# A change to a kernel

A Trainium2 kernel in raw Bass. Each change is traced through the code before it is run; then its result is given, and at the end why.

## The inputs

From the reference program:

~~~python
kernel_name = 'mk_seq_preln_d1_jaxref_r4_335a24'
~~~

The reference program's inputs, by name, type and shape:

~~~text
L0_attn_x: float32 [8, 1024, 256]
L0_attn_ln_g: float32 [256]
L0_attn_ln_b: float32 [256]
L0_attn_W_in: float32 [1024, 256]
L0_attn_conv_w: float32 [512, 4]
L0_attn_conv_b: float32 [512]
L0_attn_W_xp: float32 [48, 512]
L0_attn_W_dt: float32 [512, 16]
L0_attn_b_dt: float32 [512]
L0_attn_A_log: float32 [512, 16]
L0_attn_D: float32 [512]
L0_attn_W_out: float32 [256, 512]
L0_ffn_router_w: float32 [256, 8]
L0_ffn_router_b: float32 [8]
L0_ffn_we_gate: float32 [8, 256, 256]
L0_ffn_we_up: float32 [8, 256, 256]
L0_ffn_we_down: float32 [8, 256, 256]
~~~

## The kernel

This version passes the check below. Parts that the changes do not touch are left out, as marked.

~~~python
from contextlib import ExitStack
import numpy as np
import concourse.bass as bass
from concourse import mybir
F32 = mybir.dt.float32
U32 = mybir.dt.uint32
ALU = mybir.AluOpType
ACT = mybir.ActivationFunctionType
AX_X = mybir.AxisListType.X
P = 128
BATCH, SEQ, DM = 8, 1024, 256
DI, NS, TAPS, RANK = 512, 16, 4, 16
NE = 8
T = 512
NQ = BATCH * SEQ // T
QT = T // P
DC = DM // P
CC = DI // P
R = 4
G = NS // R
J = P // 32
UN = CC * G
EPS = 1e-5
CAP = NQ * T + P
ZERO_PAGE = NE * CAP
ROWS = ZERO_PAGE + P
RW = DM + 2
NOWHERE = 4.0 * NQ * T
LAST = 3 * NE - 2
NTH = 16
# ... lines 31 to 37 stand in the diff
class Batch:
    def __init__(self, q, before):
        self.q, self.b = q, q % 3
        self.ready = UN * (q + 1)
        self.nk = LAST if q == NQ - 1 else 2 * QT if q > 0 else 1
        self.tiles = before.tiles + before.nk if before else 0
        rows = [(k, t) for k in range(2) for t in range(QT)]
        a_slot = 2 if q >= NQ - 2 else 2
        self.scatter = {row: self.ready + SCATTER + n // a_slot for n, row in enumerate(rows)}
        self.swap = self.scatter[0, QT - 1]
        if q == NQ - 1:
            first = max(self.ready + TAIL_AT, before.at[-1] + 1)
            self.at = [first + k for k in range(self.nk)]
        elif q == NQ - 2:
            self.at = [self.ready + k for k in [18, 19, 21, 23, 24, 25, 26, 30]]
        else:
            self.at = [self.ready + k for k in TILE_AT[2 * QT - self.nk:]]
ALL = []
for q in range(NQ):
    ALL.append(Batch(q, ALL[-1] if ALL else None))
TILES = 2 * QT * NQ + NE - 1
assert ALL[-1].tiles + ALL[-1].nk == TILES
NT, NK = QT * NQ, LAST
BEGINS = {}
for g in ALL:
    for k in range(g.nk):
        assert g.at[k] not in BEGINS and g.at[k] > max(BEGINS, default=-99)
        BEGINS[g.at[k]] = g, k
TOTAL_SLOTS = ALL[-1].at[-1] + 9
def scattered(s):
    return [(g.q, k, t) for g in ALL for (k, t), at in g.scatter.items() if at == s]
def tiles_in(s, late=None):
# ... lines 70 to 98 stand in the diff
    return listed(MAKES, MAKES0, s, place)
def taken_in(s, place):
    return listed(TAKES, TAKES0, s, place)
TURNED, DOWN = [], []
for s in range(FIRST, TOTAL_SLOTS):
    for _ in tiles_in(s - 3, False):
        DOWN.append((s, len(TURNED)))
    for _ in tiles_in(s, False):
        TURNED.append((s, len(DOWN)))
RESULTS_BEFORE = [sum(d[0] < s for d in DOWN) for s, _ in TURNED]
TOKENS_BEFORE = [n for _, n in DOWN]
TOKENS_WITH = [sum(t[0] <= s for t in TURNED) for s, _ in DOWN]
LATE = len(TURNED)
RING = [item for s in range(FIRST, TOTAL_SLOTS) for place in range(5) for item in made_in(s, place)]
MADE = {item: k + 1 for k, item in enumerate(RING)}
TAKEN = {item: k + 1 for k, item in enumerate(RING)}
FIVE = sum(q == 0 and name[0] in "XUWPZ" or name == "D0" and q == 0 for q, name in RING)
assert all(q == 0 for q, _ in RING[:FIVE])
BANK = {item: k % 5 if k < FIVE else 0 for k, item in enumerate(RING)}
BEFORE = {}
for k, item in enumerate(RING):
    BEFORE[item] = next((o for o in reversed(RING[max(0, k - 5):k]) if BANK[o] == BANK[item]), None)
MADE_ALL, TAKEN_ALL = {}, {}
for q, name in RING:
    MADE_ALL[q, name[0]] = MADE[q, name]
    TAKEN_ALL[q, name[0]] = TAKEN[q, name]
def mamba_moe(nc, x, w_in, w_xp, w_dt, w_out, w_moe, chan, a_log, ln_gb, r_w, r_b, consts, out):
    with ExitStack() as ctx:
        def sb(name, shape, dt=F32):
            return ctx.enter_context(nc.sbuf_tensor(name, shape, dt))
        def ps(name, shape):
# ... lines 130 to 133 left out
        def lies(at, *shape):
            n, names = int(np.prod(shape)), "abcd"[:len(shape)]
            flat = arena[:, at:at + n]
# ... lines 137 to 140 left out
        d_conv = lies(2048, CC, TAPS, P)
        xnT = lies(4096, DC, T)
        ubuf = lies(5120, 2, T + TAPS - 1)
        dtb = lies(6150, 2, T)
        dtub = lies(7174, 2, T)
# ... lines 146 to 152 left out
        w_xp_s = sb("w_xp_s", [P, CC, RANK + 2 * NS])
        w_out_s = sb("w_out_s", [P, CC, DM])
        chan_s = sb("chan_s", [P, CC, TAPS + 3])
        a_s = sb("a_s", [P, UN, J])
        ln_s = sb("ln_s", [P, 2, DC])
        rw_s = sb("rw_s", [P, DC, NE])
        rb_s = sb("rb_s", [P, NE])
        const_s = sb("const_s", [P, 2 * P + 32 + 2 * NE + NT + NK])
        ident = const_s[:, 0:P]
        sumsel = const_s[:, P:P + 32]
        before = const_s[:, P + 32:2 * P + 32]
        ones = const_s[:, 2 * P + 32 + NE:2 * P + 33 + NE].to_broadcast([P, P])
        iota = const_s[:, 2 * P + 32:2 * P + 32 + NE]
        ones_e = const_s[:, 2 * P + 32 + NE:2 * P + 33 + NE]
        AT = 2 * P + 32 + 2 * NE
        rows_k = const_s[:, AT:AT + NT]
        iota_k = const_s[:, AT + NT:AT + NT + NK]
        lane = sb("lane", [P, 2])
        token = sb("token", [P, NT])
        nhalf = sb("nhalf", [P, QT])
        eps = sb("eps", [P, QT])
        one = sb("one", [P, QT])
        share = sb("share", [P, QT])
        mshare = sb("mshare", [P, QT])
        zero3 = sb("zero3", [P, TAPS - 1])
        d_skip = sb("d_skip", [P, CC, P])
        w_e = sb("w_e", [P, 2, DC * 2 * DM + 2 * DM])
        xs = sb("xs", [P, 3, QT, DM])
        xn_t = sb("xn_t", [P, QT * DM])
        xn = xn_t[:, :].rearrange("p (i d) -> p i d", d=DM)
        xfT = xn_t[:, :].rearrange("p (c t) -> p c t", t=T)
        total = sb("total", [P, 2, QT])
        square = sb("square", [P, 2, QT])
        rst = sb("rst", [P, 2, QT, 13])
# ... lines 187 to 193 stand in the diff
        xf = sb("xf", [P, 2, QT, RW])
        lg = sb("lg", [P, QT, NE])
        mx = sb("mx", [P, QT, 8])
        ix = sb("ix", [P, QT, 8], U32)
        gap = sb("gap", [P, QT, 2])
        wv = sb("wv", [P, 2, QT])
        hot = sb("hot", [P, 2, QT, NE])
        r5 = sb("r5", [P, QT + 2, NE])
        row2 = sb("row2", [P, 2, QT, NE])
        posf = sb("posf", [P, 2, QT])
        pos = sb("pos", [P, 2, 2, QT], U32)
        count_e = sb("count_e", [P, NE + 1])
        upto = sb("upto", [P, NE + 1])
        some = sb("some", [P, NE + 1])
        taken = sb("taken", [P, NE])
# ... lines 209 to 216 stand in the diff
        tb = sb("tb", [P, 3, LAST], U32)
        te_pad = sb("te_pad", [P, NE], U32)
        xt = sb("xt", [P, NX, RW])
        xT = sb("xT", [P, 2, DC, P])
        yt = sb("yt", [P, NY, DM])
        th = sb("th", [P, 2, DC, P])
        hT = sb("hT", [P, 2, DC, P])
        hT2 = b_bc[:, 0:2, 0:DM].rearrange("p b (c t) -> p b c t", t=P)
        nothing = sz[:, 0, 0, 0:RW]
        dA = ps("dA", [P, J, T])
        yps = ps("yps", [P, T])
        ring = ps("ring", [P, T])
        p_a = ps("p_a", [P, 2 * DM])
        p_g = ps("p_g", [P, 4, P])
        bc_d = nc.dram_tensor("bc_d", (2 * NS, T), F32, kind="Internal").ap()
        dt_d = nc.dram_tensor("dt_d", (2, 2, CC, P, T), F32, kind="Internal").ap()
        sorted_x = nc.dram_tensor("sorted_x", (ROWS, RW), F32, kind="Internal").ap()
        s_w = sem("s_w")
        s_w2 = sem("s_w2")
        s_init = sem("s_init")
        s_diag = sem("s_diag")
        s_a = sem("s_a")
        s_x = [sem(f"s_x{i}") for i in range(3)]
        s_tot = sem("s_tot")
        s_mean = [sem(f"s_mean{k}") for k in range(2)]
        s_sq = [sem(f"s_sq{k}") for k in range(2)]
        s_pow = [sem(f"s_pow{k}") for k in range(2)]
        s_rs = [sem(f"s_rs{k}") for k in range(2)]
        s_xs = sem("s_xs")
        s_xn = sem("s_xn")
        s_ring = sem("s_ring")
        s_ract = sem("s_ract")
# ... lines 249 to 252 left out
        s_dt = sem("s_dt")
        s_e = sem("s_e")
        s_s = sem("s_s")
        s_one = sem("s_one")
        s_l = sem("s_l")
        s_t = sem("s_t")
        s_sp = sem("s_sp")
        s_sub = sem("s_sub")
# ... lines 261 to 290 left out
        s_xt = [sem(f"s_xt{i}") for i in range(NX)]
# ... lines 292 to 315 left out
        def wait(eng, s, value):
            if value > 0:
                eng.wait_ge(s, value)
# ... lines 319 to 333 left out
        def _(sp):
# ... lines 335 to 337 left out
                             (chan_s[:], chan), (w_in_s[:], w_in)):
                sp.dma_start(dst, src).then_inc(s_w, 16)
            for dst, src in ((w_xp_s, w_xp), (w_dt_s, w_dt), (a_s, a_log), (w_out_s, w_out), (rw_s, r_w), (rb_s, r_b)):
                sp.dma_start(dst[:], src).then_inc(s_w2, 16)
            sp.dma_start(xs[:, 1], x_v[1]).then_inc(s_x[1], 16)
            def load_x(q):
                wait(sp, s_x2w, 16 * (q - 2))
                wait(sp, s_xf, q - 2)
                sp.dma_start(xs[:, q % 3], x_v[q]).then_inc(s_x[q % 3], 16)
            def store_bc(q):
                wait(sp, s_ract, TAKEN[q, "P0"])
                for g in range(G):
                    wait(sp, s_b[g], 64 * q)
                    wait(sp, s_c[g], 64 * q)
                sp.dma_start(bc_d, xd[RANK:RANK + 2 * NS, :]).then_inc(s_bcw, 16)
            def load_b(q, g):
                wait(sp, s_bcw, 16 * q + 16)
                wait(sp, s_dbu, UN * q - G + g + 1)
                for r in range(R):
                    src = bc_d[R * g + r:R * g + r + 1, :].to_broadcast([32, T])
                    sp.dma_start(b_bc[32 * r:32 * r + 32, g, :], src).then_inc(s_b[g], 16)
            def load_c(q, g):
                used = UN * q - G + g + 1
                wait(sp, s_bcw, 16 * q + 16)
                wait(sp, s_m2, used)
                wait(sp, s_hp, used)
                if q % 2 == 1:
                    sp.wait_ge(s_last, UN * (q // 2) + UN - G + g + 1)
                for r in range(R):
                    src = bc_d[NS + R * g + r:NS + R * g + r + 1, :].to_broadcast([32, T])
                    sp.dma_start(c_bc[32 * r:32 * r + 32, g, :], src).then_inc(s_c[g], 16)
# ... lines 369 to 375 stand in the diff
                used = G * (CC * q + c - 1)
                sp.wait_ge(s_dtw[c % 2], 32 * (2 * q + c // 2 + 1))
                wait(sp, s_exp, J * used)
                wait(sp, s_dbu, used)
                for k, (dst, s) in enumerate(((rep_dt, s_rdt), (rep_dtu, s_rdtu))):
                    src = dt_d[q % 2, k, c].rearrange("(j d) t -> d j t", j=J)
                    for r in part:
                        sp.dma_start(dst[32 * r:32 * r + 32, c % 2], src).then_inc(s[c % 2], 16)
            def store_x2(q):
                wait(sp, s_ract, TAKEN_ALL[q, "O"])
                sp.dma_start(out_v[q], xs[:, q % 3]).then_inc(s_x2w, 16)
            def tile_row(eng, g, k):
                return eng.value_load(tb[0:1, g.b, k:k + 1], min_val=0, max_val=ZERO_PAGE)
            def load_tile(g, k):
                v = g.tiles + k
                if k == 0:
                    scattered_all(sp, 0, g.q)
                    scattered_all(sp, 1, g.q)
                    sp.wait_ge(s_te, g.q + 1)
                    if g.q == NQ - 1:
                        sp.wait_ge(s_zero, 16 * (NE + 1))
                wait(sp, s_add, 16 * (v - NX + 1))
                at = tile_row(sp, g, k)
                sp.dma_start(xt[:, v % NX, :], sorted_x[bass.ds(at, P), :]).then_inc(s_xt[v % NX], 16)
            chosen = {}
            def load_expert(g, k):
                v = g.tiles + k
                sp.wait_ge(s_te, g.q + 1)
                e = chosen[v] = sp.value_load(te[0:1, g.b, k:k + 1], min_val=0, max_val=NE - 1)
                wait(sp, s_tg, v - 1)
                sp.dma_start(w_e[:, v % 2, 0:DC * 2 * DM],
                             w_moe[bass.ds(e, 1), :, 0:DC * 2 * DM].rearrange("a p n -> p (a n)")).then_inc(s_wgu[v % 2], 16)
            def load_down(g, k):
                v = g.tiles + k
                e = chosen.pop(v)
                wait(sp, s_td, v - 1)
                sp.dma_start(w_e[:, v % 2, DC * 2 * DM:DC * 3 * DM],
                             w_moe[bass.ds(e, 1), :, DC * 2 * DM:DC * 3 * DM].rearrange("a p n -> p (a n)")).then_inc(s_wdn[v % 2], 16)
            def no_tokens(e):
                sp.wait_ge(s_none, 2)
                if e < NE:
                    sp.wait_ge(s_pad, 1)
                    at = sp.value_load(te_pad[0:1, e:e + 1], min_val=0, max_val=ZERO_PAGE - T - P)
                    dst, n = sorted_x[bass.ds(at, T + P), :].rearrange("(k p) d -> p k d", p=P), (T + P) // P
                else:
                    dst, n = sorted_x[ZERO_PAGE:ROWS, :].rearrange("(k p) d -> p k d", p=P), 1
                sp.dma_start(dst, nothing.unsqueeze(1).to_broadcast([P, n, RW])).then_inc(s_zero, 16)
            def load_late(e):
                if e < 4:
                    sp.wait_ge(s_ring, max(MADE_ALL[NQ - 1, kind] for kind in "ZW"))
                elif e < 6:
                    sp.wait_ge(s_ring, MADE_ALL[NQ - 1, "D"])
                    sp.wait_ge(s_bcw, 16 * NQ)
                    for i in range(2):
                        sp.wait_ge(s_dtw[i], 64 * NQ)
                else:
                    sp.wait_ge(s_exp, J * (UN * NQ - G))
                    sp.wait_ge(s_dbu, UN * NQ - G)
                sp.dma_start(arena[:, 6 * DM * e:6 * DM * (e + 1)], w_moe[e]).then_inc(s_wall, 16)
            sp.wait_ge(s_init, 11)
            sp.wait_ge(s_w2, 96)
# ... lines 437 to 443 stand in the diff
                if n == 4 and 0 <= q - 1 < NQ:
                    store_x2(q - 1)
                if n == 4 and 2 <= q + 2 < NQ:
                    load_x(q + 2)
                for g, k in tiles_in(s - 1, False):
                    load_down(g, k)
                for g, k in tiles_in(s + 1):
                    load_tile(g, k)
                if q >= 0 and front and n >= 12:
                    load_b(q + 1, n - 12)
                if s == -12:
                    for g in range(G):
                        load_b(0, g)
                if q == NQ - 1 and n in (4, 5, 6, 7, 9, 10, 13, 14):
                    load_late((4, 5, 6, 7, 9, 10, 13, 14).index(n))
                if 0 <= q < NQ and n in (0, 4, 8):
                    load_rep(q, n // G + 1, (0, 1))
                if q >= 0 and front and n == 12 or s == -9:
                    load_rep(q + 1, 0, (0, 1))
                if 0 <= q < NQ and n - 1 in (0, 4, 8):
                    load_rep(q, (n - 1) // G + 1, (2, 3))
                if q >= 0 and front and n - 1 == 12 or s == -9:
                    load_rep(q + 1, 0, (2, 3))
                if n == 0 and 0 <= q < NQ:
                    load_c(q, G - 1)
                if front and n >= 13:
                    load_c(q + 1, n - 13)
                for g, k in tiles_in(s + 1, False):
                    load_expert(g, k)
                if q == NQ - 1:
                    for e, at in enumerate((11, 11, 12, 12, 13, 13, 14, 14, 15)):
                        if n == at:
# ... lines 476 to 479 left out
        def _(pe):
# ... lines 481 to 487 left out
            def in_proj(q, ch):
                name = f"U{ch}" if ch < CC else f"Z{ch - CC}"
                pe.wait_ge(s_ract, TAKEN_ALL[q, "X"])
# ... lines 491 to 493 left out
            def conv(q, c):
                if q == 0:
                    pe.wait_ge(s_diag, (TAPS + 1) * (c + 1))
                pe.wait_ge(s_ract, TAKEN[q, f"U{c}"])
# ... lines 498 to 500 left out
            def x_proj(q):
# ... lines 502 to 504 left out
                for c in range(CC):
                    last = pe.matmul(bank(q, "P0")[0:RANK + 2 * NS, :], w_xp_s[:, c, :], uc[:, q % 2, c, :], start=c == 0, stop=c == CC - 1)
                last.then_inc(s_ring, 1)
            def dt_proj(q, c):
                pe.wait_ge(s_ract, TAKEN[q, "P0"])
                pe.matmul(bank(q, f"D{c}"), w_dt_s[:, c * P:(c + 1) * P], xd[:], start=True, stop=True).then_inc(s_ring, 1)
            def out_proj(q, a):
                pe.wait_ge(s_yg, CC * (q + 1))
                pe.wait_ge(s_xs, q + 1)
                for i in range(2 * a, 2 * a + 2):
                    for c in range(CC):
# ... lines 516 to 524 left out
            def router(q):
                pe.wait_ge(s_ract, TAKEN_ALL[q, "F"])
# ... lines 527 to 548 left out
            def make(item):
                last = BEFORE[item]
                if last:
                    pe.wait_ge(s_ract, TAKEN[last])
# ... lines 553 to 557 left out
                if kind == "Z":
                    in_proj(q, CC + c)
# ... lines 560 to 563 left out
                if kind == "D":
# ... lines 565 to 573 left out
            def weigh(u):
# ... lines 575 to 578 left out
                if g == 0:
                    wait(pe, s_yg, CC * q + c)
                    pe.matmul(yps[:], d_skip[:, c, :], uc[:, q % 2, c, :], start=True, stop=False, skip_group_check=True)
# ... lines 582 to 597 left out
            def tile_transpose(g, k):
                v = g.tiles + k
                pe.wait_ge(s_xt[v % NX], 16 * (v // NX + 1))
                wait(pe, s_xv, v)
                wait(pe, s_yv, RESULTS_BEFORE[v])
                for c in range(DC):
                    last = pe.transpose(p_a[:, c * P:(c + 1) * P], xt[:, v % NX, c * P:(c + 1) * P], ident)
# ... lines 605 to 615 left out
            def late_transpose(g, k):
                v = g.tiles + k
                pe.wait_ge(s_xt[v % NX], 16 * (v // NX + 1))
# ... lines 619 to 622 left out
                for c in range(DC):
                    last = pe.transpose(dA[:, 2 + v % 2, c * P:(c + 1) * P], xt[:, v % NX, c * P:(c + 1) * P], ident)
                last.then_inc(s_ta, 1)
            expert = {}
            def late_gate_up(g, k):
# ... lines 628 to 631 left out
                if v == LATE:
                    pe.wait_ge(s_yg, CC * NQ)
# ... lines 634 to 683 left out
        def _(act):
            act.wait_ge(s_w, 80)
            act.wait_ge(s_init, 11)
            def decay_rates():
                act.wait_ge(s_w2, 96)
                act.activation(a_s[:], a_s[:], ACT.Exp).then_inc(s_a, 1)
                act.wait_ge(s_a, 1)
                act.activation(a_s[:], a_s[:], ACT.Copy, scale=-1.0).then_inc(s_a, 1)
                act.wait_ge(s_a, 2)
            def diagonals(c):
                for k in range(TAPS):
                    act.activation(d_conv[:, c, k, :], ident, ACT.Copy, scale=chan_s[:, c, k:k + 1]).then_inc(s_diag, 1)
                act.activation(d_skip[:, c, :], ident, ACT.Copy, scale=chan_s[:, c, TAPS + 2:TAPS + 3]).then_inc(s_diag, 1)
# ... lines 697 to 712 left out
            def squares(k, q):
# ... lines 714 to 717 left out
                for i in range(QT):
                    last = act.activation(unread[:, i, 0:DM], xs[:, q % 3, i, :], ACT.Square, bias=rst[:, k, i, 11:12], accum_out=square[:, k, i:i + 1])
                last.then_inc(s_sq[k], 1)
            def norm_x(q):
                act.wait_ge(s_rs[0], q + 1)
                for i in range(QT):
                    last = act.activation(xn[:, i, :], xs[:, q % 3, i, :], ACT.Identity, scale=rst[:, 0, i, 5:6], bias=rst[:, 0, i, 7:8])
                last.then_inc(s_xn, 1)
                act.wait_ge(s_xn, q + 1)
                for i in range(QT):
                    last = act.activation(xs[:, q % 3, i, :], xs[:, q % 3, i, :], ACT.Identity, scale=rst[:, 0, i, 8:9], bias=rst[:, 0, i, 9:10])
                last.then_inc(s_xs, 1)
            def norm_x2(q):
                act.wait_ge(s_rs[1], q + 1)
                for i in range(QT):
                    last = act.activation(xf[:, q % 2, i, 0:DM], xs[:, q % 3, i, :], ACT.Identity, scale=rst[:, 1, i, 1:2], bias=rst[:, 1, i, 3:4])
                last.then_inc(s_xf, 1)
                act.wait_ge(s_tables, 5)
                act.activation(xf[:, q % 2, :, DM + 1].bitcast(U32), token[:, QT * q:QT * q + QT], ACT.Copy).then_inc(s_token, 1)
            def take_u(q, c):
                v = CC * q + c
                if v >= 2:
                    act.wait_ge(s_ring, MADE[(v - 2) // CC, f"W{(v - 2) % CC}"])
                head = zero3[:] if q % 2 == 0 else halo[:, c, :]
                act.activation(ubuf[:, c % 2, 0:TAPS - 1], head, ACT.Copy).then_inc(s_halo, 1)
                act.wait_ge(s_halo, v + 1)
                if q % 2 == 0:
                    act.activation(halo[:, c, :], bank(q, f"U{c}")[:, T - TAPS + 1:T], ACT.Copy)
                act.activation(ubuf[:, c % 2, TAPS - 1:], bank(q, f"U{c}"), ACT.Copy).then_inc(s_ract, 1)
            def take_conv(q, c):
                wait(act, s_yg, CC * (q - 2) + c + 1)
                act.activation(uc[:, q % 2, c, :], bank(q, f"W{c}"), ACT.Identity, bias=chan_s[:, c, TAPS:TAPS + 1]).then_inc(s_ract, 1)
            def take_z(q, c):
                if q >= 2:
                    act.wait_ge(s_ring, MADE_ALL[q - 2, "O"])
                act.activation(sz[:, q % 2, c, :], bank(q, f"Z{c}"), ACT.Copy).then_inc(s_ract, 1)
            def take_xd(q):
                wait(act, s_bcw, 16 * q)
                n = RANK + 2 * NS
                act.activation(xd[0:n, :], bank(q, "P0")[0:n, :], ACT.Copy).then_inc(s_ract, 1)
            def take_dt(q, c):
                wait(act, s_dtw[c % 2], 32 * (2 * q + c // 2))
# ... lines 760 to 776 stand in the diff
            def silu_z(q):
                act.wait_ge(s_ract, TAKEN_ALL[q, "Z"])
                act.activation(sz[:, q % 2], sz[:, q % 2], ACT.Silu).then_inc(s_sz, 1)
            def take(item):
                q, name = item
                if name == "SU":
                    return silu_u(q)
                if name == "SZ":
                    return silu_z(q)
                if name[0] == "E":
                    return exp_abs(q, int(name[1]))
                if name[0] == "L":
                    return log_one(q, int(name[1]))
                act.wait_ge(s_ring, MADE[item])
                kind, c = name[0], int(name[1])
                if kind == "X":
                    if q >= 1:
                        act.wait_ge(s_ring, MADE_ALL[q - 1, "Z"])
                    act.activation(xnT[:, c, :], bank(*item), ACT.Identity,
                                   scale=ln_s[:, 0, c:c + 1], bias=ln_s[:, 1, c:c + 1]).then_inc(s_ract, 1)
                if kind == "U":
                    take_u(q, c)
                if kind == "W":
                    take_conv(q, c)
                if kind == "Z":
                    take_z(q, c)
                if kind == "P":
                    take_xd(q)
                if kind == "D":
                    take_dt(q, c)
                if kind == "O":
# ... lines 808 to 811 left out
                    last.then_inc(s_ract, 1)
                if kind == "F":
                    if q + 2 < NQ:
                        act.wait_ge(s_ring, MADE_ALL[q + 2, "X"])
                    act.activation(xfT[:, c, :], ring[:], ACT.Copy).then_inc(s_ract, 1)
                if kind == "R":
                    wait(act, s_lg, LG * q)
                    act.activation(lg[:], ring[:, 0:QT * NE].rearrange("p (i e) -> p i e", e=NE), ACT.Copy).then_inc(s_ract, 1)
                if kind == "K":
                    wait(act, s_state, q)
                    act.activation(r5[:], ring[:, 0:(QT + 2) * NE].rearrange("p (i e) -> p i e", e=NE), ACT.Copy).then_inc(s_ract, 1)
            def decay(u, j):
# ... lines 824 to 826 left out
                if u == 0:
                    act.wait_ge(s_ract, TAKEN[RING[FIVE - 1]])
# ... lines 829 to 831 left out
                act.activation(dA[:, j, :], rep_dt[:, c % 2, j, :], ACT.Exp, scale=a_s[:, n, j:j + 1]).then_inc(s_exp, 1)
# ... lines 833 to 838 left out
            def keep3(u):
# ... lines 840 to 845 left out
                act.activation(hs[:, u % 3, 3, T - 1:T], carry[:, n, 3:4], ACT.Copy, scale=c_bc[:, n % G, T - 1:T]).then_inc(s_last, 1)
            def gap_exp(q):
                act.wait_ge(s_gap, q + 1)
                act.activation(gap[:, :, 1], gap[:, :, 0], ACT.Exp).then_inc(s_ge, 1)
# ... lines 850 to 859 left out
            def take_y(g, k):
# ... lines 861 to 864 left out
                wait(act, s_add, 16 * (v - NY + 1))
                act.activation(yt[:, v % NY, :], p_a[:, DM:2 * DM], ACT.Copy, scale=xt[:, v % NX, DM:DM + 1]).then_inc(s_yv, 1)
# ... lines 867 to 871 left out
            def tanh(g, k):
# ... lines 873 to 875 left out
                act.activation(th[:, v % 2], gate(g, v), ACT.Tanh, scale=0.5).then_inc(s_tanh, 1)
# ... lines 877 to 934 left out
        def _(dve):
            def tables():
                dve.wait_ge(s_w, 80)
                dve.tensor_reduce(lane[:, 0:1], before, AX_X, ALU.add).then_inc(s_tables, 1)
                dve.tensor_scalar(r5[:, QT, :], iota, float(CAP), None, ALU.mult).then_inc(s_tables, 1)
                dve.tensor_scalar(r5[:, QT + 1, :], iota, 0.0, None, ALU.mult).then_inc(s_tables, 1)
                dve.wait_ge(s_tables, 1)
                dve.tensor_scalar(lane[:, 1:2], lane[:, 0:1], -1.0, float(P - 1), ALU.mult, ALU.add).then_inc(s_tables, 1)
                dve.wait_ge(s_tables, 4)
                dve.tensor_scalar(token[:], rows_k, lane[:, 1:2], None, ALU.add).then_inc(s_tables, 1)
                dve.tensor_scalar(past[:, :, NE + 1], rows_k[:, 0:LAST], 1.0, None, ALU.mult).then_inc(s_tables, 1)
            def scan(u, j):
                q, n = u // UN, u % UN
                first = q % 2 == 0
                init = 0.0 if first else carry[:, n, j:j + 1]
# ... lines 950 to 952 left out
                if not first:
                    dve.wait_ge((s_carry01, s_carry01, s_carry2, s_carry3)[j], UN * (q // 2) + n + 1)
                return dve.tensor_tensor_scan(out_ap, dA[:, j, :], hs[:, u % 3, j, :], init, ALU.mult, ALU.add)
            def unit_first(u):
# ... lines 957 to 962 left out
                dve.tensor_tensor(hs[:, u % 3, 0:2], dA[:, 0:2], c_bc[:, g, :].unsqueeze(1).to_broadcast([P, 2, T]),
                                  ALU.mult).then_inc(s_m01, 1)
# ... lines 965 to 968 left out
            def unit_last(u):
# ... lines 970 to 972 left out
                dve.tensor_tensor(hs[:, u % 3, 2], dA[:, 2], c_bc[:, g, :], ALU.mult).then_inc(s_m2, 1)
            def gated(q, c):
                dve.wait_ge(s_ymm, UN * q + G * (c + 1))
                dve.wait_ge(s_sz, q + 1)
                dve.tensor_tensor(sz[:, q % 2, c, :], yps[:], sz[:, q % 2, c, :], ALU.mult).then_inc(s_yg, 1)
            def route(q):
# ... lines 979 to 984 left out
                dve.wait_ge(s_ract, TAKEN[q, "R0"])
# ... lines 986 to 994 left out
            def weights(q):
# ... lines 996 to 1003 left out
                then(dve.tensor_scalar(wv[:, 0], e, 1.0, 2.0, ALU.add, ALU.mult))
                then(dve.reciprocal(w0, wv[:, 0]))
                then(dve.tensor_tensor(wv[:, 1], w0, e, ALU.mult))
            def place(q):
# ... lines 1008 to 1014 left out
                dve.wait_ge(s_ract, TAKEN[q, "K0"])
                dve.wait_ge(s_init, 11)
                dve.wait_ge(s_tables, 6)
                a = step_of(dve.tensor_tensor(row2[:], hot[:], r5[:, 0:QT, :].unsqueeze(1).to_broadcast([P, 2, QT, NE]), ALU.mult))
                b = step_of(dve.tensor_tensor(full[:, :, 1:NTH], r5[:, QT + 1, :].unsqueeze(2).to_broadcast([P, NE, NTH - 1]),
                                              rows_k[:, 0 if last else 1:NTH - 1 if last else NTH].unsqueeze(1).to_broadcast([P, NE, NTH - 1]),
# ... lines 1021 to 1024 left out
                a2 = step_of(dve.tensor_reduce(posf[:], row2[:], AX_X, ALU.add))
                dve.wait_ge(s_place, b)
                c = step_of(dve.tensor_reduce(count_e[:, 1:NE + 1], full[:, :, 1:NTH], AX_X, ALU.add))
# ... lines 1028 to 1031 left out
                e = step_of(dve.tensor_tensor_scan(upto[:], ones_e.to_broadcast([P, NE + 1]), count_e[:], 0.0, ALU.mult, ALU.add))
                dve.wait_ge(s_place, e)
                f = step_of(dve.tensor_tensor(past[:, 0:nk, 0:NE + 1], upto[:].unsqueeze(1).to_broadcast([P, nk, NE + 1]),
                                              iota_k[:, 0:nk].unsqueeze(2).to_broadcast([P, nk, NE + 1]), ALU.is_le))
                g5 = step_of(dve.scalar_tensor_tensor(base[:, 1:NE + 1], upto[:, 0:NE], -float(P), head[:], ALU.mult, ALU.add))
# ... lines 1037 to 1040 left out
                dve.tensor_reduce(tef[:, 0:nk], past[:, 0:nk, 1:NE], AX_X, ALU.add).then_inc(s_past, 1)
# ... lines 1042 to 1045 left out
                k = step_of(dve.tensor_tensor(past[:, 0:nk], past[:, 0:nk], step[:].unsqueeze(1).to_broadcast([P, nk, NE + 2]), ALU.mult))
                dve.wait_ge(s_place, j)
                dve.scalar_tensor_tensor(r5[:, QT + 1, :], taken[:], -float(P), r5[:, QT + 1, :], ALU.mult, ALU.add).then_inc(s_state, 1)
                dve.tensor_copy(te[:, g.b, 0:nk], tef[:, 0:nk])
                dve.wait_ge(s_place, k)
                m = step_of(dve.tensor_reduce(tbf[:, 0:nk], past[:, 0:nk], AX_X, ALU.add))
# ... lines 1052 to 1054 left out
            def activate(g, k):
                v = g.tiles + k
                dve.wait_ge(s_tanh, v + 1)
                dve.scalar_tensor_tensor(th[:, v % 2], th[:, v % 2], 1.0, gate(g, v), ALU.add, ALU.mult).then_inc(s_ga, 1)
# ... lines 1059 to 1063 left out
                dve.tensor_tensor(hT[:, v % 2], th[:, v % 2], up(g, v), ALU.mult).then_inc(s_h, 1)
            for s in range(FIRST, TOTAL_SLOTS):
# ... lines 1066 to 1084 left out
                if tail and n == 0:
                    gated(q - 1, CC - 1)
# ... lines 1087 to 1091 left out
        def _(pool):
# ... lines 1093 to 1104 left out
            def deviation(k, q):
# ... lines 1106 to 1114 left out
                then(col(12), square[:, k], share[:], ALU.mult)
                then(col(0), col(12), eps[:], ALU.add)
                then(col(1), col(0), nhalf[:], ALU.pow)
                if k == 1:
                    pool.tensor_tensor(col(3), col(11), col(1), ALU.mult).then_inc(s_rs[k], 1)
                    return
                then(col(9), col(11), col(1), ALU.mult)
                then(col(8), col(1), one[:], ALU.add)
                then(col(4), col(1), col(1), ALU.mult)
                then(col(6), col(4), col(12), ALU.mult)
                then(col(10), col(6), eps[:], ALU.add)
                then(col(3), col(10), nhalf[:], ALU.pow)
                pool.tensor_tensor(col(5), col(1), col(3), ALU.mult)
                pool.tensor_tensor(col(7), col(9), col(3), ALU.mult).then_inc(s_rs[k], 1)
            def mean(k, q):
                if k == 0:
                    pool.wait_ge(s_tot, q + 1)
                else:
                    pool.wait_ge(s_ract, TAKEN_ALL[q, "O"])
                wait(pool, s_xs if k == 0 else s_xf, q)
                pool.tensor_tensor(rst[:, k, :, 11], total[:, k], mshare[:], ALU.mult).then_inc(s_mean[k], 1)
            def drive(u):
                q, n = u // UN, u % UN
                c, g = n // G, n % G
                pool.wait_ge(s_rdtu[c % 2], 64 * (2 * q + c // 2 + 1))
                pool.wait_ge(s_b[g], 64 * (q + 1))
                wait(pool, s_ymm, u - 2)
                pool.tensor_tensor(hs[:, u % 3], rep_dtu[:, c % 2], b_bc[:, g, :].unsqueeze(1).to_broadcast([P, J, T]), ALU.mult).then_inc(s_dbu, 1)
            def weigh(u):
                q, n = u // UN, u % UN
                g = n % G
                pool.wait_ge(s_h3, u + 1)
# ... lines 1147 to 1168 stand in the diff
                pool.wait_ge(s_token, q + 1)
                if k == 1:
                    pool.wait_ge(s_swap, q + 1)
                if q == NQ - 1:
                    pool.wait_ge(s_zero, 16 * (NE + 1))
                pool.indirect_dma_start(out=sorted_x, out_offset=bass.IndirectOffsetOnAxis(ap=pos[:, q % 2, k, t:t + 1], axis=0),
                                        in_=xf[:, q % 2, t, :], in_offset=None).then_inc(s_sct[k][q % 2], 16)
            def add_rows(g, k):
                v = g.tiles + k
                pool.wait_ge(s_yv, v + 1)
                pool.wait_ge(s_x2w, 16 * (g.q + 1))
                wait(pool, s_add, 16 * v)
                number = xt[:, v % NX, DM + 1:DM + 2].bitcast(U32)
                pool.indirect_dma_start(out=out_rows, out_offset=bass.IndirectOffsetOnAxis(ap=number, axis=0), in_=yt[:, v % NY, :], in_offset=None,
                                        bounds_check=NQ * T - 1, oob_is_err=False, compute_op=ALU.add).then_inc(s_add, 16)
            def no_token():
                pool.wait_ge(s_ring, MADE_ALL[NQ - 2, "O"])
                pool.memset(nothing, 0.0).then_inc(s_none, 1)
                pool.wait_ge(s_none, 1)
                pool.memset(nothing[:, DM + 1:DM + 2].bitcast(U32), int(NOWHERE)).then_inc(s_none, 1)
            for s in range(FIRST, TOTAL_SLOTS):
                q, n = s // UN, s % UN
                if 0 <= s + 1 < UN * NQ:
                    drive(s + 1)
                for p in ahead(s, 9, -19):
                    mean(0, p)
                for g, k in tiles_in(s - 4, False):
                    add_rows(g, k)
                for g, k in tiles_in(s - 5, True):
                    add_rows(g, k)
                for p, k, t in scattered(s):
                    scatter(p, k, t)
                for p in ahead(s, 10, -16):
                    deviation(0, p)
                if 0 <= s < UN * NQ:
                    weigh(s)
                if n == 3 and 0 <= q - 1 < NQ:
# ... lines 1206 to 1220 stand in the diff
def kernel(**inputs):
    import concourse.bacc as bacc
    from concourse.bass_utils import run_bass_kernel_spmd
    i = {k[3:]: np.asarray(v) for k, v in inputs.items()}
    def rows(a, k):
        return a.reshape(k, P, -1).transpose(1, 0, 2)
    def cols(a, k):
        return a.reshape(k, P).T
    w_dt = np.zeros((P, DI), np.float32)
    w_dt[:RANK] = i["attn_W_dt"].T
    chan = np.concatenate([rows(i["attn_conv_w"], CC)] + [cols(i[n], CC)[:, :, None] for n in
                          ("attn_conv_b", "attn_b_dt", "attn_D")], axis=2)
    a_log = i["attn_A_log"].reshape(CC, J, 32, G, R).transpose(4, 2, 0, 3, 1).reshape(P, UN, J)
    moe = np.concatenate(
        [np.concatenate([i["ffn_we_gate"], i["ffn_we_up"]], axis=2).reshape(NE, DC, P, 2 * DM).transpose(0, 2, 1, 3).reshape(NE, P, -1),
         i["ffn_we_down"].reshape(NE, DC, P, DM).transpose(0, 2, 1, 3).reshape(NE, P, -1)], axis=2)
    lane = np.arange(P)
    consts = np.concatenate([np.eye(P), lane[:, None] % 32 == np.arange(32)[None, :],
                             lane[:, None] < lane[None, :], np.ones((P, P)), np.tile(np.arange(NE), (P, 1)),
                             np.ones((P, NE)), np.tile(P * np.arange(NT), (P, 1)), np.tile(np.arange(NK), (P, 1))],
                            axis=1).astype(np.float32)
    arrays = {
        "x": i["attn_x"],
        "w_in": rows(i["attn_W_in"].T, DC),
        "w_xp": rows(i["attn_W_xp"].T, CC),
        "w_dt": w_dt,
        "w_out": rows(i["attn_W_out"].T, CC),
        "w_moe": moe,
        "chan": chan,
        "a_log": a_log,
# ... lines 1251 to 1265 left out
~~~

## The check

Each version is built for the chip and then run in the instruction-level simulator with its race detector on. The run must end, and the outputs must be finite and agree with the reference within bounds. A version can fail by a data race, a semaphore race, a deadlock, NaN or inf, wrong values, a read of memory that it has not written, or a refusal by the build. The simulator fills memory that was never written with NaN and refuses most reads of bytes that still belong to an earlier tile. The race detector takes semaphore waits and drains, with what follows from them, as order. Queue order serves between TensorE's matmuls and transposes, except in the row-tile case below; on another engine it does not order a compute instruction's write after an earlier compute instruction's read, whatever the distance. It also counts as data races, when nothing orders them, two engines on one PSUM bank and 32-partition quadrant, reads included; two matmuls from different row tiles of one tiling mode into one bank and quadrant; and two Pool instructions in which different Q7 cores both read or both write the same 16 partitions, the cores being counted from each operand's start partition. A wait on an engine's compute instruction covers its earlier compute instructions. Most reads of SBUF or PSUM bytes last written under another tensor's name are refused, padding included.

## Change 1, to the kernel above

~~~diff
--- before.py
+++ after.py
@@ -31,7 +31,7 @@
 FIRST = -UN - 7
 SCATTER = 8
 LG, PL, WT = 2, 13, 3
-NX, NY = 7, 2
+NX, NY = 6, 2
 LATE_FROM = UN * NQ + 1
 TILE_AT = [17, 20, 22, 24, 26, 28, 29, 31]
 TAIL_AT = 9
@@ -70,29 +70,40 @@
     return [BEGINS[s]] if s in BEGINS and late in (None, s >= LATE_FROM) else []
 MAKES = {(-21, 2): ["X0"], (-20, 1): ["X1"], (-20, 3): ["U0"], (-19, 4): ["U1"], (-17, 1): ["W0"], (-17, 2): ["W1"],
          (-14, 0): ["U2"], (-14, 1): ["U3"], (-12, 0): ["W2"], (-12, 4): ["W3"], (-11, 2): ["P0"], (-10, 3):
-         ["D0"], (-9, 1): ["Z0"], (-8, 1): ["Z2"], (-8, 3): ["Z1"], (-7, 0): ["Z3"], (-6, 0): ["D1"], (-2, 0):
-         ["D2"], (0, 4): ["D3"], (16, 2): ["O0"], (17, 3): ["O1"], (20, 1): ["F0"], (20, 4): ["F1"], (21, 0):
+         ["D0"], (-9, 0): ["D1"], (-9, 2): ["Z0"], (-8, 1): ["Z2"], (-8, 3): ["Z1"], (-7, 0): ["Z3"], (-2, 0):
+         ["D2"], (-1, 0): ["D3"], (16, 2): ["O0"], (17, 3): ["O1"], (20, 1): ["F0"], (20, 4): ["F1"], (21, 0):
          ["R0"], (24, 0): ["K0"]}
 TAKES = {(-20, 0): ["X0"], (-20, 2): ["X1"], (-19, 2): ["U0"], (-18, 0): ["U1"], (-17, 1): ["W0"], (-16, 1): ["W1"],
          (-14, 4): ["U2"], (-13, 1): ["U3"], (-12, 0): ["W2"], (-11, 1): ["W3"], (-11, 2): ["SU"], (-10, 1):
-         ["P0"], (-9, 0): ["D0", "E0"], (-9, 3): ["Z0"], (-8, 0): ["L0"], (-8, 1): ["Z2"], (-7, 0): ["Z1"], (-7,
-         4): ["Z3"], (-6, 0): ["SZ"], (-6, 1): ["D1"], (-5, 1): ["E1"], (-3, 0): ["L1"], (-1, 0): ["D2", "E2"],
-         (0, 1): ["L2"], (1, 3): ["D3", "E3"], (2, 2): ["L3"], (17, 2): ["O0"], (18, 1): ["O1"], (20, 2):
+         ["P0"], (-9, 0): ["D0"], (-9, 2): ["D1", "E0"], (-9, 4): ["Z0"], (-8, 0): ["L0"], (-8, 1): ["Z2"], (-7, 0): ["Z1"], (-7,
+         4): ["Z3"], (-6, 0): ["SZ"], (-1, 0): ["D2"], (-1, 2): ["D3", "E2"],
+         (0, 1): ["L2"], (17, 2): ["O0"], (18, 1): ["O1"], (20, 2):
          ["F0"], (20, 3): ["F1"], (21, 3): ["R0"], (24, 0): ["K0"]}
 MAKES0 = {(-20, 1): ["X0", "X1"], (-19, 1): ["U0", "U1"], (-18, 1): ["W0", "U2"], (-17, 1): ["W1", "U3"], (-16, 1):
          ["W2"], (-15, 1): ["W3"], (-14, 1): ["P0"], (-13, 1): ["D0"], (-12, 1): ["Z0", "Z1"], (-11, 1): ["Z2",
-         "Z3"], (-4, 1): ["D1"], (-1, 2): ["D2"], (0, 4): ["D3"], (16, 2): ["O0"], (17, 3): ["O1"], (20, 1):
+         "Z3"], (-4, 1): ["D1"], (-1, 1): ["D2"], (-1, 3): ["D3"], (16, 2): ["O0"], (17, 3): ["O1"], (20, 1):
          ["F0"], (20, 4): ["F1"], (21, 0): ["R0"], (24, 0): ["K0"]}
 TAKES0 = {(-20, 2): ["X0"], (-20, 3): ["X1"], (-19, 2): ["U0"], (-19, 3): ["U1"], (-18, 2): ["W0"], (-18, 3): ["U2"],
          (-17, 2): ["W1"], (-17, 3): ["U3"], (-16, 2): ["W2"], (-15, 2): ["W3"], (-15, 3): ["SU"], (-14, 2):
          ["P0"], (-13, 2): ["D0"], (-13, 3): ["E0"], (-12, 2): ["L0"], (-11, 0): ["Z0"], (-11, 1): ["Z1"], (-10,
          0): ["Z2"], (-10, 1): ["Z3"], (-9, 1): ["SZ"], (-4, 2): ["D1"], (-4, 3): ["E1"], (-2, 3): ["L1"], (-1,
-         3): ["D2"], (-1, 4): ["E2"], (0, 4): ["L2"], (1, 3): ["D3", "E3"], (2, 2): ["L3"], (17, 2): ["O0"],
+         2): ["D2"], (-1, 4): ["D3", "E2"], (0, 2): ["L2"], (17, 2): ["O0"],
          (18, 1): ["O1"], (20, 2): ["F0"], (20, 3): ["F1"], (21, 3): ["R0"], (24, 0): ["K0"]}
 def listed(table, first, s, place):
     return [(q, k) for q in range(NQ) for k in (table if q > 0 else first).get((s - UN * q, place), [])]
 def pieces(s, at, first):
     return [(q, c) for q in range(NQ) for c in range(CC) if s == UN * q + (at if q > 0 else first)[c]]
+def groups(q):
+    return ((0, 1), (1, 1), (2, 2)) if q == 0 else ((0, 2), (2, 2))
+def group_at(s, at, first):
+    return [(q, k) for q in range(NQ) for k in range(len(groups(q))) if s == UN * q + (at if q > 0 else first)[k]]
+def group_of(q, c):
+    return next(k for k, (first, n) in enumerate(groups(q)) if first <= c < first + n)
+def done_groups(q, k):
+    return sum(len(groups(p)) for p in range(q)) + k + 1
+def columns(q, k):
+    c, n = groups(q)[k]
+    return slice(c % 2, c % 2 + n)
 def ahead(s, n, second):
     return [q for q in range(NQ) if s == (second if q == 1 else UN * (q - 2) + n)]
 def made_in(s, place):
@@ -187,7 +198,7 @@
         halo = sb("halo", [P, CC, TAPS - 1])
         uc = sb("uc", [P, 2, CC, T])
         sz = sb("sz", [P, 2, CC, T])
-        t_s = sb("t_s", [P, T])
+        t_s = sb("t_s", [P, 2, T])
         b_bc = sb("b_bc", [P, G, T])
         c_bc = sb("c_bc", [P, G, T])
         carry = sb("carry", [P, UN, J])
@@ -209,8 +220,9 @@
         head = sb("head", [P, NE])
         base = sb("base", [P, NE + 2])
         step = sb("step", [P, NE + 2])
-        past = sb("past", [P, LAST, NE + 2])
-        full = sb("full", [P, NE, NTH])
+        past_t = sb("past", [P, NE + 2, LAST])
+        past = past_t[:, :, :].rearrange("p e k -> p k e")
+        full = past_t[:, 0:NE - 2].rearrange("p e k -> p (e k)")[:, 0:NE * NTH].rearrange("p (e h) -> p e h", h=NTH)
         tef = sb("tef", [P, LAST])
         tbf = sb("tbf", [P, LAST])
         te = sb("te", [P, 3, LAST], U32)
@@ -369,7 +381,7 @@
             def store_dt(q, c):
                 wait(sp, s_rdt[c % 2], 64 * (2 * (q - 2) + c // 2 + 1))
                 wait(sp, s_rdtu[c % 2], 64 * (2 * (q - 2) + c // 2 + 1))
-                sp.wait_ge(s_dt, CC * q + c + 1)
+                sp.wait_ge(s_dt, done_groups(q, group_of(q, c)))
                 for k, src in enumerate((dtb, dtub)):
                     sp.dma_start(dt_d[q % 2, k, c], src[:, c % 2, :]).then_inc(s_dtw[c % 2], 16)
             def load_rep(q, c, part):
@@ -437,7 +449,7 @@
             for s in range(FIRST, TOTAL_SLOTS):
                 q, n = s // UN, s % UN
                 front = 0 <= q + 1 < NQ
-                for p, k in pieces(s, (-4, -1, 1, 6), (-10, -1, 3, 6)):
+                for p, k in pieces(s, (-5, -5, 3, 3), (-10, -1, 3, 3)):
                     store_dt(p, k)
                 if q >= 0 and front and n == 7 or s == -13:
                     store_bc(q + 1)
@@ -760,17 +772,20 @@
                 act.activation(dtub[:, c % 2, :], bank(q, f"D{c}"), ACT.Abs, bias=chan_s[:, c, TAPS + 1:TAPS + 2])
                 act.activation(dtb[:, c % 2, :], bank(q, f"D{c}"), ACT.Relu, bias=chan_s[:, c, TAPS + 1:TAPS + 2]).then_inc(s_ract, 1)
             def exp_abs(q, c):
-                v = CC * q + c
-                act.wait_ge(s_ract, TAKEN[q, f"D{c}"])
-                act.activation(dtub[:, c % 2, :], dtub[:, c % 2, :], ACT.Exp, scale=-1.0).then_inc(s_e, 1)
-                act.wait_ge(s_e, v + 1)
-                wait(act, s_sub, v)
-                act.activation(t_s[:], dtub[:, c % 2, :], ACT.Identity, bias=1.0).then_inc(s_one, 1)
-                act.wait_ge(s_one, v + 1)
-                act.activation(t_s[:], t_s[:], ACT.Identity, bias=1.0, scale=-1.0).then_inc(s_s, 1)
+                k = group_of(q, c)
+                of, v = columns(q, k), done_groups(q, k)
+                act.wait_ge(s_ract, TAKEN[q, f"D{sum(groups(q)[k]) - 1}"])
+                act.activation(dtub[:, of, :], dtub[:, of, :], ACT.Exp, scale=-1.0).then_inc(s_e, 1)
+                act.wait_ge(s_e, v)
+                wait(act, s_sub, v - 1)
+                act.activation(t_s[:, of], dtub[:, of, :], ACT.Identity, bias=1.0).then_inc(s_one, 1)
+                act.wait_ge(s_one, v)
+                act.activation(t_s[:, of], t_s[:, of], ACT.Identity, bias=1.0, scale=-1.0).then_inc(s_s, 1)
             def log_one(q, c):
-                act.wait_ge(s_t, CC * q + c + 1)
-                act.activation(dtub[:, c % 2, :], dtub[:, c % 2, :], ACT.Ln, bias=1.0).then_inc(s_l, 1)
+                k = group_of(q, c)
+                of = columns(q, k)
+                act.wait_ge(s_t, done_groups(q, k))
+                act.activation(dtub[:, of, :], dtub[:, of, :], ACT.Ln, bias=1.0).then_inc(s_l, 1)
             def silu_u(q):
                 act.wait_ge(s_ract, TAKEN_ALL[q, "W"])
                 act.activation(uc[:, q % 2], uc[:, q % 2], ACT.Silu).then_inc(s_uc, 1)
@@ -1147,22 +1162,24 @@
                 pool.wait_ge(s_c[g], 64 * (q + 1))
                 end = T - 1 if q % 2 == 0 else T
                 pool.tensor_tensor(hs[:, u % 3, 3, 0:end], hs[:, u % 3, 3, 0:end], c_bc[:, g, 0:end], ALU.mult).then_inc(s_hp, 1)
-            def round_off(q, c):
-                pool.wait_ge(s_s, CC * q + c + 1)
-                pool.tensor_tensor(t_s[:], t_s[:], dtub[:, c % 2, :], ALU.add).then_inc(s_t, 1)
-            def less_lost(q, c):
-                v = CC * q + c
-                pool.wait_ge(s_l, v + 1)
-                pool.wait_ge(s_t, v + 1)
-                pool.tensor_tensor(dtub[:, c % 2, :], dtub[:, c % 2, :], t_s[:], ALU.add).then_inc(s_sub, 1)
-            def plus_relu(q, c):
-                v = CC * q + c
-                pool.wait_ge(s_sub, v + 1)
-                pool.tensor_tensor(dtb[:, c % 2, :], dtb[:, c % 2, :], dtub[:, c % 2, :], ALU.add).then_inc(s_sp, 1)
-            def dtu(q, c):
-                pool.wait_ge(s_sp, CC * q + c + 1)
+            def round_off(q, k):
+                of = columns(q, k)
+                pool.wait_ge(s_s, done_groups(q, k))
+                pool.tensor_tensor(t_s[:, of], t_s[:, of], dtub[:, of, :], ALU.add).then_inc(s_t, 1)
+            def less_lost(q, k):
+                of = columns(q, k)
+                pool.wait_ge(s_l, done_groups(q, k))
+                pool.wait_ge(s_t, done_groups(q, k))
+                pool.tensor_tensor(dtub[:, of, :], dtub[:, of, :], t_s[:, of], ALU.add).then_inc(s_sub, 1)
+            def plus_relu(q, k):
+                of = columns(q, k)
+                pool.wait_ge(s_sub, done_groups(q, k))
+                pool.tensor_tensor(dtb[:, of, :], dtb[:, of, :], dtub[:, of, :], ALU.add).then_inc(s_sp, 1)
+            def dtu(q, k):
+                of, (c, n) = columns(q, k), groups(q)[k]
+                pool.wait_ge(s_sp, done_groups(q, k))
                 pool.wait_ge(s_uc, q + 1)
-                pool.tensor_tensor(dtub[:, c % 2, :], dtb[:, c % 2, :], uc[:, q % 2, c, :], ALU.mult).then_inc(s_dt, 1)
+                pool.tensor_tensor(dtub[:, of, :], dtb[:, of, :], uc[:, q % 2, c:c + n, :], ALU.mult).then_inc(s_dt, 1)
             def scatter(q, k, t):
                 pool.wait_ge(s_pos, q + 1)
                 pool.wait_ge(s_w12, WT * (q + 1))
@@ -1206,15 +1223,15 @@
                     deviation(1, q - 1)
                 if s == UN * (NQ - 1) + 8:
                     no_token()
-                for p, k in pieces(s, (-8, -3, 0, 2), (-11, -1, 1, 2)):
+                for p, k in group_at(s, (-8, 0), (-11, -1, 1)):
                     less_lost(p, k)
                 if n == 2 and 0 <= q - 1 < NQ:
                     mean(1, q - 1)
-                for p, k in pieces(s, (-7, -2, 0, 4), (-11, -1, 1, 4)):
+                for p, k in group_at(s, (-7, 1), (-11, -1, 1)):
                     plus_relu(p, k)
-                for p, k in pieces(s, (-9, -4, -1, 1), (-12, -3, 0, 1)):
+                for p, k in group_at(s, (-9, -1), (-12, -3, 0)):
                     round_off(p, k)
-                for p, k in pieces(s, (-6, -2, 0, 4), (-11, -1, 1, 4)):
+                for p, k in group_at(s, (-6, 2), (-11, -1, 2)):
                     dtu(p, k)
 def program(nc, args):
     mamba_moe(nc, *args)
~~~

### Trace

1. Hunks in order.
 - `NX` goes 7 to 6, which affects `xt`, `s_xt` and tile indices modulo NX.
 - The four place tables move D1, D2, D3 and their E/L items. E1/L1 leave the q>0 table, and E3/L3 leave both tables. `groups`, `group_at`, `group_of`, `done_groups` and `columns` are new.
 - `t_s` becomes [P,2,T].
 - `past` is now a permuted view of `past_t`, and `full` aliases its first rows.
 - `store_dt` waits by group, and its slots change.
 - `exp_abs`, `log_one`, `round_off`, `less_lost`, `plus_relu` and `dtu` work on one or two columns, with s_e, s_one, s_s, s_t, s_l, s_sub, s_sp and s_dt counted by group.
 - The Pool slots change.

2. Space. `t_s` adds 2048 B per partition, `full` drops 8*16*4 = 512 B, and `xt` drops 258*4 = 1032 B. The net growth is 504 B. The total cannot be formed from the printed lines.

3. `NX` = 6. `load_tile` waits `s_add` ≥ 16*(v-NX+1) = 16*(v-5), so tile v-6 has been added before its buffer is refilled. At v=6 that is 16, one tile done. Readers wait `s_xt[v % NX]` at 16*(v//NX+1). The indices agree.

4. `full` over `past_t`. LAST = 22. `past_t[:, 0:6]` holds 132 elements, and 128 are used, in rows 0 to 5. Does this destroy the constant column `past[:, :, NE + 1]`? That is row 9, so it is untouched. Step f rewrites columns 0 to 8 before they are used. It waits `s_place` ≥ e, and e comes after c, the reader of `full` on the same engine. A wait on e covers c. Lines after c are left out, so any further reader of `full` is not judged.

5. Group counts. q=0 has groups (0,1),(1,1),(2,2) with counts 1, 2, 3. q=1 has (0,2),(2,2) with counts 4, 5. The last, q=15, has 3+28+1 = 32 and 33. `columns` gives 0:1, 1:2, 0:2 for q=0 and 0:2, 0:2 after that. `exp_abs` waits for `D{sum(groups(q)[k]) - 1}`, which is D0, D1, D3 for q=0 and D1, D3 for q>0. The last member of each group is right. For `t_s`, `wait(act, s_sub, v - 1)` means the previous group's last reader of `t_s` has finished.

6. Ring counting. `MADE` and `TAKEN` are both k+1 in the order of `RING`, which is the make order. `s_ract` is raised by ScalarE in take order. The two orders must therefore be equal, both within a batch and across batches 16 slots apart. The moved D items have to be tested for that.

7. Make order around the first collision. The first 16 entries are batch 0 items (FIVE = 2+4+4+1+4+1 = 16). The entries that follow, in absolute slots, are:
 - X0 of q=1 at (-5,2): 17.
 - D1 of q=0 at (-4,1): 18.
 - X1 of q=1 at (-4,1): 19.
 - U0 of q=1 at (-4,3): 20.
 - U1 of q=1 at (-3,4): 21.
 - Slot -1 place 1 now holds D2 of q=0 (`(-1, 1): ["D2"]`) and W0 of q=1 (`(-17, 1)`, -17+16 = -1). `listed` runs q upward, so D2 is 22 and W0 is 23.
 - W1 of q=1 at (-1,2): 24.
 - D3 of q=0 at (-1,3): 25.

8. Take order at the same point.
 - X0 of q=1 at (-4,0), then D1 of q=0 and X1 of q=1 at (-4,2), U0 at (-3,2), U1 at (-2,0). These match 17 to 21.
 - W0 of q=1 comes from `(-17, 1): ["W0"]`, which is slot -1 place 1.
 - D2 of q=0 comes from `TAKES0` `(-1, 2)`, slot -1 place 2.
 
 W0 is therefore taken before D2, although D2 is made first.

9. Could ScalarE run place 2 before place 1? Its slot loop is left out. The tables settle the question: W3 is taken at (-11,1) and "SU" at (-11,2), and `silu_u` waits `TAKEN_ALL[q, "W"]`, an increment from ScalarE's own take of W3. With the places reversed, ScalarE would hang on itself even before the change. Place 1 therefore precedes place 2.

10. TensorE at slot -1. `make` for W0 of q=1 looks up `BEFORE`. Entries from index 16 on all have `BANK` 0, so BEFORE is D2 of q=0. The wait is `pe.wait_ge(s_ract, TAKEN[last])`, which is s_ract ≥ 22. After U1 of q=1 is taken, s_ract stands at 21, and only the next take in ScalarE's stream makes it 22.

11. ScalarE at slot -1. `take` of W0 runs `act.wait_ge(s_ring, MADE[item])`, which is s_ring ≥ 23. TensorE has raised it to 22 with D2. The 23rd increment is W0's own matmul, which stands behind s_ract ≥ 22. D2's take follows W0's in ScalarE's in-order stream. Each engine waits for the other, and the printed increments offer no other source.

12. Did the old tables have this? Old makes at slot -1 were W0 of q=1 (place 1), then D2 of q=0 and W1 of q=1 (place 2). The takes were W0 (place 1), D2 (place 3), then W1 at (0,1). The orders were equal. The cycle belongs to the moved entries.

13. Later places have the same inversion. D3 of q=0 is made at (-1,3), after W1 of q=1 at (-1,2), but taken at (-1,4), before W1 at (0,1). For q>0, D3 is made at (-1,0) before the next batch's W0 at place 1, yet it is taken at place 2 after W0, which is taken at place 1. In the steady state D3(q) and W0(q+1) would block each other in the same way. D0/D1/Z0 (makes -10.3, -9.0, -9.2; takes -9.0, -9.2, -9.4) are in order.

14. Remaining pieces, briefly. For q=0 group 2, `round_off` is at 0, `less_lost` and `plus_relu` at 1, `dtu` at 2 and `store_dt` at 3. `dtu` reads `uc[:, q % 2, c:c + n, :]` of the same shape [P,n,T] and waits `s_sp` and `s_uc`. `store_dt` for columns 2 and 3 waits count 3, which `dtu` of that group gives. These operands are all SBUF, so Pool may use them. Nothing here would fail earlier.

15. Weighing. The cycle between TensorE (s_ract ≥ 22) and ScalarE (s_ring ≥ 23) at slot -1 does not depend on timing and is met before any output is written. No race or unwritten read was found ahead of it. The forecast is a deadlock. What remains uncertain is the hidden ScalarE loop and the hidden space total.

Verdict before the run: it deadlocks (chance of passing: 4 in 100).

### Result

The version deadlocked.

~~~text
DeadlockException: Deadlock detected!
simulate(): machine quiescent with 6 timeline(s) still parked — deadlock:
  Core 0: ACT waits for PE, PE waits for ACT.
  Core 0: ACT is stuck at I-15077 (Activation, kernel.py:761): s_ring (Sem119) is 22 and must be >= 23. PE I-6977 (Matmult, kernel.py:511) would add 1, but comes 4 instructions after I-6973, where PE is stuck; 377 more instructions would add to it.
  Core 0: PE is stuck at I-6973 (EventSemaphore, just before kernel.py:511): s_ract (Sem120) is 21 and must be >= 22. ACT I-15077 (Activation, kernel.py:761) would add 1, but ACT is stuck at it; 378 more instructions would add to it.
  Core 0: SP is stuck at I-136 (DMACopy, kernel.py:386): s_dt (Sem125) is 2 and must be >= 3. PL I-30193 (TensorTensor, kernel.py:1182) would add 1, but comes 15 instructions after I-30169, where PL is stuck; 30 more instructions would add to it.
  Core 0: DVE is stuck at I-23465 (EventSemaphore, just before kernel.py:970): s_exp (Sem147) is 2 and must be >= 3. ACT I-15084 (Activation, kernel.py:847) would add 1, but comes 5 instructions after I-15077, where ACT is stuck; 1021 more instructions would add to it.
  Core 0: PL is stuck at I-30169 (EventSemaphore, just before kernel.py:1164): s_h3 (Sem154) is 0 and must be >= 1. DVE I-23466 (TensorScalarPtr, kernel.py:970) would add 1, but comes 1 instruction after I-23465, where DVE is stuck; 255 more instructions would add to it.
~~~

## Trying a fix

Steps 8 to 11 and 13 found it. ACT's stop at s_ring 22 of 23 is W0 of q=1; PE's at s_ract 21 of 22 is the wait meant for D2's take. The tables must list makes and takes alike: both D2 and D3 before the next batch's W0, for q=0 and later.

~~~diff
--- before.py
+++ after.py
@@ -77,10 +77,10 @@
          (-14, 4): ["U2"], (-13, 1): ["U3"], (-12, 0): ["W2"], (-11, 1): ["W3"], (-11, 2): ["SU"], (-10, 1):
          ["P0"], (-9, 0): ["D0"], (-9, 2): ["D1", "E0"], (-9, 4): ["Z0"], (-8, 0): ["L0"], (-8, 1): ["Z2"], (-7, 0): ["Z1"], (-7,
-         4): ["Z3"], (-6, 0): ["SZ"], (-1, 0): ["D2"], (-1, 2): ["D3", "E2"],
+         4): ["Z3"], (-6, 0): ["SZ"], (-1, 0): ["D2", "D3"], (-1, 2): ["E2"],
          (0, 1): ["L2"], (17, 2): ["O0"], (18, 1): ["O1"], (20, 2):
          ["F0"], (20, 3): ["F1"], (21, 3): ["R0"], (24, 0): ["K0"]}
 MAKES0 = {(-20, 1): ["X0", "X1"], (-19, 1): ["U0", "U1"], (-18, 1): ["W0", "U2"], (-17, 1): ["W1", "U3"], (-16, 1):
          ["W2"], (-15, 1): ["W3"], (-14, 1): ["P0"], (-13, 1): ["D0"], (-12, 1): ["Z0", "Z1"], (-11, 1): ["Z2",
-         "Z3"], (-4, 1): ["D1"], (-1, 1): ["D2"], (-1, 3): ["D3"], (16, 2): ["O0"], (17, 3): ["O1"], (20, 1):
+         "Z3"], (-4, 1): ["D1"], (-1, 1): ["D2", "D3"], (16, 2): ["O0"], (17, 3): ["O1"], (20, 1):
          ["F0"], (20, 4): ["F1"], (21, 0): ["R0"], (24, 0): ["K0"]}
 TAKES0 = {(-20, 2): ["X0"], (-20, 3): ["X1"], (-19, 2): ["U0"], (-19, 3): ["U1"], (-18, 2): ["W0"], (-18, 3): ["U2"],
@@ -88,5 +88,5 @@
          ["P0"], (-13, 2): ["D0"], (-13, 3): ["E0"], (-12, 2): ["L0"], (-11, 0): ["Z0"], (-11, 1): ["Z1"], (-10,
          0): ["Z2"], (-10, 1): ["Z3"], (-9, 1): ["SZ"], (-4, 2): ["D1"], (-4, 3): ["E1"], (-2, 3): ["L1"], (-1,
-         2): ["D2"], (-1, 4): ["D3", "E2"], (0, 2): ["L2"], (17, 2): ["O0"],
+         1): ["D2", "D3"], (-1, 4): ["E2"], (0, 2): ["L2"], (17, 2): ["O0"],
          (18, 1): ["O1"], (20, 2): ["F0"], (20, 3): ["F1"], (21, 3): ["R0"], (24, 0): ["K0"]}
 def listed(table, first, s, place):
~~~

Both streams now run D2, D3, W0, W1 at each batch boundary, at the first since `listed` puts the lower q first, at the later ones since place 0 comes before place 1, and the rest of the ring order agrees. D3 of q=0 is taken earlier and waits for D1's store, whose `dtu` is in slot -1 and needs no later take. The left-out readers of `full`, now sharing bytes with `past`, and the left-out engine loops remain the risk. No space is added, so a pass is the likelier result. Chance of passing: 80 in 100.

The patched version passed the check.

The run confirms the patched version, not run on a chip. It cures the inversions and undoes nothing of the grouping. At the first boundary W0 of q=1 now stands behind the take of D3 of q=0, where change 1 put only D2 before it, and that take waits for D1's store. "both D2 and D3 before the next batch's W0" is one way: W0, D2, D3, W1 in both streams keeps equal order too. No run tested the q>0 hunk alone.

## Why change 1 failed

The deciding rule is that where each make waits for the take of the item made just before it, and each take waits for its own make, two in-order streams have to meet the items in one order. It comes from the code: `MADE` and `TAKEN` are both built from `RING`, and from index 16 on `BANK` is 0 for every item, so `BEFORE` is always the item made just before. Before the change the entries of the two tables agreed where batches overlap.

A chip would hang as well (not run). The Trainium skill's hang guide counts unsatisfiable semaphore waits among hang causes, and its PSUM page gives ScalarE a strict FIFO queue and starts matmuls in program order.

The trace in hindsight. The forecast before the first run was right, and steps 7, 8, 10 and 11 decided it. Step 9 inferred the place order from "SU" and W3 because ScalarE's loop is left out, and the parked instructions agree with it. The first run also settles the space doubt of steps 2 and 15, since the build got through. Step 13 named two further inversions, D3 against W1 in the first batch and D3(q) against W0(q+1). The patched version has neither; no run shows them failing on their own. Its pass also answers step 4's open point for the check: no left-out reader of `full` or `past` was reported.

To carry over. When a change moves entries in make and take tables that share one numbering, merge the overlapping batches slot by slot and place by place, and compare the two orders, in the first batch and in the steady state alike.
